# Retiming of the early row-head stages, the SP order of factor stores, and the PE order of the third Strassen product

A Trainium2 kernel in raw Bass, reviewed for correctness before it was run.

## The reference

~~~python
import numpy as np
import jax
import jax.numpy as jnp
def _softmax(x, axis=-1):
    return jax.nn.softmax(x, axis=axis)
def _gelu(x):
    return jax.nn.gelu(x, approximate=True)
def _silu(x):
    return jax.nn.silu(x)
def _sigmoid(x):
    return jax.nn.sigmoid(x)
def _layernorm(x, axis=-1, eps=1e-05):
    m = jnp.mean(x, axis=axis, keepdims=True)
    v = jnp.var(x, axis=axis, keepdims=True)
    return (x - m) / jnp.sqrt(v + eps)
def _scatter_add(tgt, idx, src, axis=0):
    return tgt.at[idx].add(src)
def _segment_sum(src, seg, n):
    return jax.ops.segment_sum(src, seg, n)
kernel_name = 'mk_adj_preln_d1_adj_r2_b2a7dd'
def setup_inputs(seed: int=0):
    np.random.seed(seed)
    _w = jnp.asarray
    def _rec_inputs():
        import jax
        import jax.numpy as jnp
        _gk = jax.random.key(seed)
        x = 7.22e-05 + 1 * jax.random.normal(jax.random.fold_in(_gk, 1), (4096, 512), jnp.float32)
        _a = jax.random.bernoulli(jax.random.fold_in(_gk, 2), 0.00195312, (4096, 4096))
        _a = jnp.logical_or(_a, jnp.swapaxes(_a, -1, -2))
        _a = jnp.logical_or(_a, jnp.eye(4096, dtype=bool))
        _af = _a.astype(jnp.float32)
        adj = _af
        return (x, adj)
    x, adj = _rec_inputs()
    def _L0_gnn_setup():
        import jax, jax.numpy as jnp
        import numpy as np
        N = 4096
        D = 512
        key = jax.random.key(seed)
        ks = jax.random.split(key, 13)
        w_scale = 1.0 / np.sqrt(D)
        inp = {'query': jax.random.normal(ks[0], (N, D), dtype=jnp.float32), 'key': jax.random.normal(ks[1], (N, D), dtype=jnp.float32), 'value': jax.random.normal(ks[2], (N, D), dtype=jnp.float32), 'adj_matrix': jax.random.randint(ks[3], (N, N), 0, 2).astype(jnp.float32), 'Wq': jax.random.normal(ks[4], (D, D), dtype=jnp.float32) * w_scale, 'bq': jax.random.normal(ks[5], (D,), dtype=jnp.float32) * 0.01, 'Wk': jax.random.normal(ks[6], (D, D), dtype=jnp.float32) * w_scale, 'bk': jax.random.normal(ks[7], (D,), dtype=jnp.float32) * 0.01, 'Wv': jax.random.normal(ks[8], (D, D), dtype=jnp.float32) * w_scale, 'bv': jax.random.normal(ks[9], (D,), dtype=jnp.float32) * 0.01, 'Wm': jax.random.normal(ks[10], (D, D), dtype=jnp.float32) * w_scale, 'bm': jax.random.normal(ks[11], (D,), dtype=jnp.float32) * 0.01}
        return inp
    _L0_gnn_all = _L0_gnn_setup()
    _L0_gnn_in = {k: v for k, v in _L0_gnn_all.items() if k in ('key', 'value', 'Wq', 'bq', 'Wk', 'bk', 'Wv', 'bv', 'Wm', 'bm')}
    del _L0_gnn_all
    return {'x': x, 'adj': adj, 'L0_gnn_key': _L0_gnn_in['key'], 'L0_gnn_value': _L0_gnn_in['value'], 'L0_gnn_Wq': _L0_gnn_in['Wq'], 'L0_gnn_bq': _L0_gnn_in['bq'], 'L0_gnn_Wk': _L0_gnn_in['Wk'], 'L0_gnn_bk': _L0_gnn_in['bk'], 'L0_gnn_Wv': _L0_gnn_in['Wv'], 'L0_gnn_bv': _L0_gnn_in['bv'], 'L0_gnn_Wm': _L0_gnn_in['Wm'], 'L0_gnn_bm': _L0_gnn_in['bm']}
def reference(x, adj, L0_gnn_key, L0_gnn_value, L0_gnn_Wq, L0_gnn_bq, L0_gnn_Wk, L0_gnn_bk, L0_gnn_Wv, L0_gnn_bv, L0_gnn_Wm, L0_gnn_bm):
    import jax
    import jax.numpy as jnp
    def _L0_gnn_ref(query, key, value, adj_matrix, Wq, bq, Wk, bk, Wv, bv, Wm, bm):
        import jax, jax.numpy as jnp
        import numpy as np
        N = 4096
        D = 512
        q = query @ Wq.T + bq
        k = key @ Wk.T + bk
        v = value @ Wv.T + bv
        scale = q.shape[0] ** 0.5
        scores = jnp.einsum('nd,md->nm', q, k) / scale
        adj_scores = scores * adj_matrix
        adj_scores = jnp.where(jnp.abs(adj_scores) < 1e-05, -1000000000.0, adj_scores)
        prob = jax.nn.softmax(adj_scores, axis=-1)
        x = jnp.einsum('nm,md->nd', prob, v)
        return x @ Wm.T + bm
    h = jnp.maximum(_layernorm(x, axis=-1), 0.0)
    x = x + _L0_gnn_ref(h, L0_gnn_key, L0_gnn_value, adj, L0_gnn_Wq, L0_gnn_bq, L0_gnn_Wk, L0_gnn_bk, L0_gnn_Wv, L0_gnn_bv, L0_gnn_Wm, L0_gnn_bm)
    return x
_drawn_inputs = setup_inputs
def setup_inputs(seed=0):
    import zlib
    import numpy as np
    out = dict(_drawn_inputs(seed))
    spreads = {}
    factors = {'L0_gnn_bq': 64.0, 'L0_gnn_bk': 64.0, 'L0_gnn_bv': 6.089, 'L0_gnn_bm': 5.69}
    for name, (base, spread) in spreads.items():
        noise = np.random.default_rng([zlib.crc32(name.encode()), seed]).standard_normal(out[name].shape)
        drawn = base * np.exp(spread * noise) if base else spread * noise
        out[name] = jnp.asarray(drawn.astype(out[name].dtype))
    for name, factor in factors.items():
        out[name] = (out[name] * factor).astype(out[name].dtype)
    return out
~~~

## The kernel before

This version passed the check below.

Parts that the change does not touch are left out, as marked.

~~~python
import concourse.bass as bass
from concourse import mybir
from contextlib import ExitStack
def adjacency_attention(nc, x, adj, key, value, Wq, bq, Wk, bk, Wv, bv, Wm, bm, out):
    fp32 = mybir.dt.float32
    fp16 = mybir.dt.float16
    bf16 = mybir.dt.bfloat16
    i32 = mybir.dt.int32
    ALU = mybir.AluOpType
    ACT = mybir.ActivationFunctionType
    X = mybir.AxisListType.X
    ABSMAX = bass.bass_isa.ReduceOp.absmax
    P = 128
    N, D = x.shape
    M = key.shape[0]
    ND = D // P
    CW = 512
    CM = CW // P
    NC = M // CW
    NB = N // P
    STEPS = NB * NC
    PASS = 2 * NC
    NPASS = STEPS // PASS
    LAG_P = 9
    LAG_V = 11
    NPAIR = NC // 2
    ADJ_SLOTS = 2
    EPS = 1e-5
    ROOT = float(N) ** 0.5
    TOP = 8192.0
    TOPQ = TOP / 2
    PSCALE = 16384.0
    EXPONENT = 0x7F800000
    assert ROOT == 64.0 and NC == 8 and N % (2 * P) == 0 and M % CW == 0 and D == 4 * P
    ctx = ExitStack()
    with ctx:
        def sb(name, shape, dt=fp32):
            return ctx.enter_context(nc.sbuf_tensor(name, shape, dt))
        def sem(name):
            return ctx.enter_context(nc.semaphore(name))
# ... lines 41 to 57 left out
        EARLY = {"bqc": ND, "bkc": ND, "bvc": ND, "ksum": NC, "vsum": NC + 2, "wmax": 5, "wpart": 2 * ND, "bdot": ND + 1}
        SMALL = {"ast": 7, "vb": 8, "bn": 6, "mv": 2, "rstd": 3, "qst": 6, "qfirst": 6, "rsum": 3}
# ... lines 60 to 70 left out
        UNITS = [(5, 4), (7, 6)]
        FACTORS = [(w, f) for w in range(len(UNITS)) for f in ("B11", "B21", "B22", "T1", "T2", "T3", "T4")]
        kt = nc.dram_tensor("key_factors", [len(FACTORS), P, 4 * CW], fp16, kind="Internal")
        kst = sb("kst", [P, 7, NPAIR])
        fixed = sb("fixed", [P, 8])
        mhalf, half, hscale, eps, ounit, qk = [fixed[:, k:k + 1] for k in (0, 1, 3, 4, 5, 6)]
        halves, ones, one = fixed[:, 1:3], fixed[:, 7:8], fixed[0:1, 7:8]
        rs = sb("rs", [P, 2, 4, NPAIR])
        unit = sb("unit", [P, 2, NPAIR])
        cmx = sb("cmx", [P, 2, NC])
        smx = sb("smx", [P, 2, 2 * NPAIR + 2])
        psums = sb("psums", [P, 2, NPAIR])
        def bank(name):
            return ctx.enter_context(nc.psum_tensor(name, [P, 512], fp32))
        S = [bank("S0"), bank("S1")]
        R = ctx.enter_context(nc.psum_tensor("R", [P, 4, 512], fp32))
# ... lines 87 to 100 left out
        FIRST_KEYS, ADJ_TURN = 2, 5
        FILLS = ["A"] * ND
# ... lines 103 to 105 left out
        RING = [W[0], O[0], O[1], M0]
        ROUND = {0: [W[0], O[0], O[1], S[0]], 1: [W[0], O[0], O[1], S[0]], 2: [W[0], O[0], O[1], S[1]]}
        B_BANKS = [M1, W[0], O[1], M0]
        def bank_of(n):
            if FILLS[n] == "B":
                return B_BANKS[n - FILLS.index("B")]
            return ROUND.get(n // ND, RING)[n % ND]
        def pair_of_banks(n):
            h = 1 if FILLS[n] == "B" else n % ND // 2
            return R[:, 2 * h:2 * h + 2, :].rearrange("p b n -> p (b n)")
        def last_in_bank(n):
            return max((k for k in range(n) if bank_of(k) is bank_of(n)), default=None)
        def read_by_act(n):
            return FILLS[n] == "Wm^T"
# ... lines 120 to 123 left out
        V_SQUARES = [0, 0, 0, 1, 2, 3, 4, 6, 10]
        V_TILES = [0] * 10 + [4 * n for n in range(1, 9)]
        def v_tiles(s, half):
            if not (isinstance(s.t, int) and s.t < len(V_TILES) - 1):
                return range(0)
            a, b = V_TILES[s.t], V_TILES[s.t + 1]
            middle = (a + b + 1) // 2
            return range(a, middle) if half == 0 else range(middle, b)
        HS = 512.0
        def k_stage(g):
            return Kbuf[:, g * 2048:(g + 1) * 2048].rearrange("p (j d) -> p j d", j=CM)
        def k_pair(g, half, s, n=1):
            at = (g * 2 + half) * ND * CW + s * CW
            return Kbuf[:, :].bitcast(fp16)[:, at:at + n * CW]
        V_PARTS = [(g * CM, CM) for g in range(NC - 1)] + [(M // P - 4, 2), (M // P - 2, 1), (M // P - 1, 1)]
        WM_STEP, SUM_STEP, BIAS_STEP, B_STEPS, B_OUT = 6, 7, 10, {7: 0, 8: 1, 9: 2, 10: 3}, (10, 11)
        VB_LARGEST, VB_SCALES = 8, 9
        V_LOADS = [(2,), (3,), (4, 5), (6, 7, 8, 9)]
        def v_stage(j, n=1):
            if j >= M // P - 2:
                return (xr, osb)[j - (M // P - 2)][:, :]
            return Vbuf[:, (j + 2) * D:(j + 2 + n) * D]
        def v_pair(j, half):
            at = (2 * j + half) * D
            return Vbuf[:, :].bitcast(fp16)[:, at:at + D]
        FIRST_ORDER, SECOND_ORDER = [0, 1, 2, 3, 5, 4, 7, 6], [4, 0, 5, 1, 6, 2, 7, 3]
        SECOND_PROBS = [4, 5, 6, 7, 0, 1, 2, 3]
        UNIT, NU, MAKE_STEP, FIRST = 4, len(UNITS), 19, 4
        RING_Q, MIX_Q = (4, 5, 6), 7
# ... lines 153 to 159 left out
            return z_slot(j // NC % 2, group_at(i, j))
        def probs_of(i, u):
            return z_slot(u // NC % 2, probs_group_at(i, u))
        def ring(q, h, s):
            at = UNIT * 2 * ND * CW + (q * 4 + h * 2 + s) * CW
            return Kbuf[:, :].bitcast(fp16)[:, at:at + CW]
        def ring_slot(q):
            at = UNIT * 2 * ND * CW + q * 4 * CW
            return Kbuf[:, :].bitcast(fp16)[:, at:at + 4 * CW]
        def z_slot(p, g):
            return Zbuf[:, p, g * CW:(g + 1) * CW]
        SUM_U, SUM_W = [z_slot(1, one) for one, _ in UNITS], [z_slot(1, two) for _, two in UNITS]
        FULLS = [z_slot(0, 4), z_slot(0, 5)]
        mixes = Zbuf[:, 0, (NC - 2) * CW:NC * CW]
        qS = ring_slot(MIX_Q).rearrange("p (h s n) -> p h s n", h=2, s=2 * ND)
        XF = W[0]
        CHAIN = {"T1": 3, "T2": 2, "T4": 2, "T3": 3}
        PIECES = [(w, t, s) for w in range(NU) for s in range(2) for t in CHAIN]
        HEAD = {1: (1, 2, 3, 4, 4, 5), 2: (8, 9, 10, 11, 11, 12), 3: (14, 15, 16, 17, 17, 18)}
        def chain_before(m):
            return sum(CHAIN[t] for _, t, _ in PIECES[:m])
        def top_bank(what):
            return {"A": W[1], "VB": O[0]}.get(what, M1)
        def blk(ap, s):
            return ap[:, s * P:(s + 1) * P]
        w_in = [sem(f"w_in{k}") for k in range(ND)]
        m_in, wv_in, bm_in = sem("m_in"), sem("wv_in"), sem("bm_in")
        b_in = sem("b_in")
        k_in = [sem(f"k_in{g}") for g in range(NC)]
        v_in = [sem(f"v_in{g}") for g in range(len(V_PARTS))]
        x_in = sem("x_in")
        x2_in = sem("x2_in")
        adj_in = [sem(f"adj_in{s}") for s in range(ADJ_SLOTS)]
        stored = sem("stored")
        ident_ready = sem("ident_ready")
        bcol_mm, bcol, bdot_ready, w_part = sem("bcol_mm"), sem("bcol"), sem("bdot_ready"), sem("w_part")
        sum_steps, q_sum, w_sum, o_sum = sem("sum_steps"), sem("q_sum"), sem("w_sum"), sem("o_sum")
# ... lines 197 to 235 left out
        q_ready = sem("q_ready")
        scores_done = sem("scores_done")
        z1_ready = sem("z1_ready")
        abs_ready = sem("abs_ready")
# ... lines 240 to 254 left out
        res_ready = sem("res_ready")
        kb_stored, kt_stored = sem("kb_stored"), sem("kt_stored")
        kept_in, kr_in = sem("kept_in"), {q: sem(f"kr_in{q}") for q in RING_Q}
        x_step, kt_hi, kt_lo = sem("x_step"), sem("kt_hi"), sem("kt_lo")
        s_steps, s_made, s_hi, s_ready = sem("s_steps"), sem("s_made"), sem("s_hi"), sem("s_ready")
        unit_mm, p1_ready, mixed, y_ready = sem("unit_mm"), sem("p1_ready"), sem("mixed"), sem("y_ready")
        Q_SMALL = 5
        TOPS = {"A": 1, "K0": 2, "K1": 3, "K2": 4, "K3": 5, "VB": 6}
        KPAIRS = {"K0": (0, 1), "K1": (1, 2), "K2": (2, 3), "K3": (3, 4)}
        def wait(eng, s, v):
            if not (isinstance(v, int) and v <= 0):
                eng.wait_ge(s, v)
        class Step:
            def __init__(self, i, j):
                self.t, self.j, self.c, self.p = PASS * i + j, j, j % NC, (j // NC) % 2
                self.b = 2 * i + j // NC
                fixed = isinstance(i, int)
                t, b = (self.t, self.b) if fixed else (PASS + j, 2 + j // NC)
                late = fixed and i > 0
                self.has_scores = not late or t < STEPS
                self.has_max = t >= 1 and (not late or t - 1 < STEPS)
                self.has_P = t >= LAG_P and (not late or t - LAG_P < STEPS)
                self.has_V = t >= LAG_V and (not late or t - LAG_V < STEPS)
                self.i = i
                def row_at(stage, steady):
                    if fixed and self.t < 21:
                        found = [n + 1 for n in HEAD if HEAD[n][stage] == self.t]
                        return found[0] if found else None
                    if not steady:
                        return None
                    n = self.b + (3 if self.c >= 5 else 2)
                    return n if not late or n <= NB else None
                self.stats = row_at(0, self.c == 5)
                self.halves_h = row_at(1, self.c == 6)
                self.turned = row_at(2, self.c == 7)
                self.projected = row_at(3, self.c == 7)
                self.scaled = row_at(4, j in (0, NC + 4))
                self.halves_q = row_at(5, j in (0, NC + 1))
                self.has_next = not late or b + 1 < NB
                self.has_exp = b >= 1 and (not late or b - 1 < NB)
                self.has_out = b >= 2 and (not late or b - 2 < NB)
                self.more_adj = not late or t + ADJ_SLOTS < STEPS
                self.more_x = self.halves_q is not None and (not late or self.halves_q < NB)
                self.pair = NPAIR * 2 * i + (j - LAG_P) // 2
                self.p_turn = PASS // 2 * i + (j - LAG_P + 1) // 2
                self.p_before = PASS // 2 * i + (j - LAG_P) // 2
                self.v_turn = PASS // 2 * i + (j - LAG_V) // 2
                self.g = group_at(i, j)
                self.in_slot = NC * (j // NC) + (self.g if fixed and i == 1 else (FIRST_ORDER, SECOND_PROBS)[j // NC].index(self.g))
                self.strassen = self.has_scores and (not fixed or i >= FIRST - 1)
                self.unit, self.w = None, 0
                if self.strassen and UNIT <= j < NC:
                    self.w, self.unit = (j - UNIT) // 2, (j - UNIT) % 2
                elif self.strassen and j >= NC and j % 2 == 0:
                    self.w, self.unit = (j - NC) // 4, 2 + (j - NC) // 2 % 2
                self.nth = i - (FIRST - 1)
                self.prefetch = self.strassen and (not fixed or i < NPASS - 1)
                self.making = self.t - MAKE_STEP if fixed and MAKE_STEP - 1 <= self.t < MAKE_STEP + 2 * len(PIECES) else None
                self.adj_n = (PASS // ADJ_SLOTS) * i + j // ADJ_SLOTS
        def by_pool(j):
# ... lines 315 to 318 left out
        LAST = LAG_V + 5
        SECOND_ROW = 9
# ... lines 321 to 338 left out
        def rows_p(s):
            if spare(s.t - LAG_P):
                return qT[:, (s.j - LAG_P) % 2, :, :, :].rearrange("p h s n -> p h (s n)")
            return osb[:, :].bitcast(fp16).rearrange("p (h n) -> p h n", h=2) if second(s) else ph[:, :, :]
        def run(engine, step):
# ... lines 344 to 355 left out
        def _(sp):
# ... lines 357 to 371 left out
            def load_factor(what, q):
                sp.dma_start(ring_slot(q), kt[FACTORS.index(what), :, :]).then_inc(kr_in[q] if q in kr_in else kept_in, 16)
            def h_T(s):
                wait(sp, h_split, s.turned - 1)
# ... lines 376 to 390 left out
            def step(s):
                rows = row[:, :, :].rearrange("p h d -> p (h d)")
                if s.turned is not None and not (isinstance(s.t, int) and s.t < PASS):
                    h_T(s)
                if s.strassen and s.j == 5:
                    wait(sp, scores_done, s.t)
                    load_factor((1, "B21"), 4)
                if s.strassen and s.j == 6:
                    wait(sp, unit_mm, 6 * s.nth + 3)
                    load_factor((1, "T1"), 5)
                    wait(sp, scores_done, s.t)
                    load_factor((1, "B22"), 6)
                if s.strassen and s.j == 7:
                    sp.wait_ge(kt_stored, 16 * 2 * len(PIECES))
                    wait(sp, scores_done, s.t)
                    load_factor((0, "T3"), 4)
                if s.strassen and s.j == 8:
                    wait(sp, scores_done, s.t)
                    load_factor((1, "T3"), 6)
                if s.strassen and s.j == 9:
                    wait(sp, scores_done, s.t)
                    load_factor((1, "T4"), 4)
                if s.has_scores and s.more_adj:
                    wait(sp, z1_ready, s.t + 1)
                    sp.sem_inc(slot_seen, 1)
                    load_adj(s.b + (s.c + ADJ_SLOTS) // NC, group_at(s.i, s.j + ADJ_SLOTS), s.j % ADJ_SLOTS)
                if s.turned is not None and isinstance(s.t, int) and s.t < PASS:
                    h_T(s)
                if s.has_P:
                    u = s.j - LAG_P
                    wait(sp, p_lo, s.t - LAG_P + 1)
                    sp.sem_inc(split_seen, 1)
                    turn = s.t - LAG_P
                    if not isinstance(s.t, int) or turn < STEPS - NC:
                        wait(sp, pv_done, s.t - LAG_P - 1)
                    elif turn >= STEPS - NC + 2:
                        wait(sp, pv_done, turn - 3)
                    sp.sem_inc(slot_seen, 1)
                    sp.dma_start_transpose(slot_of(turn, u % 2).rearrange("p h m n -> p (h m) n"),
                                           rows_p(s).rearrange("p h n -> p (h n)"))\
                        .then_inc(pT_spare[u % 2] if spare(turn) else pT_in[u % 2], 16)
                if s.c == 4 and s.has_out and not last_out(s):
                    wait(sp, o_split, s.b - 1)
                    sp.sem_inc(split_seen, 1)
                    if s.has_next:
                        wait(sp, qp_done, s.b + 2)
                        sp.sem_inc(slot_seen, 1)
                    sp.dma_start_transpose(ho[:, :, :, :].rearrange("p h s n -> p (h s) n"), rows).then_inc(o_in, 16)
                if s.halves_q is not None:
                    wait(sp, q_split, s.halves_q - 1)
                    sp.sem_inc(split_seen, 1)
                    wait(sp, scores_done, NC * (s.halves_q - 2))
                    sp.sem_inc(slot_seen, 1)
                    sp.dma_start_transpose(qT[:, 1 - s.p, :, :, :].rearrange("p h s n -> p (h s) n"), rows).then_inc(q_in, 16)
                    if s.more_x:
                        sp.dma_start(xq[:, :], x[bass.ds(s.halves_q * P, P), :]).then_inc(x_in, 16)
                first_out = isinstance(s.t, int) and s.b == 2
                if s.c == first_out and s.has_out:
                    o = s.b - 2
                    if first_out:
                        in_pairs(sp, M // P - 2)
                    wait(sp, stored, 16 * o)
                    sp.dma_start(xr[:, :], x[bass.ds(o * P, P), :]).then_inc(x2_in, 16)
                if isinstance(s.t, int) and s.t < len(V_LOADS):
                    load_values(V_LOADS[s.t])
                if s.making is not None:
                    if s.making in (1, 3, 5, 7, 9, 11):
                        w, k = divmod(s.making // 2, 3)
                        factor, g, at = (("B11", UNITS[w][0], 0), ("B21", UNITS[w][0], 2), ("B22", UNITS[w][1], 2))[k]
                        raw = Kbuf[:, :].bitcast(fp16)[:, g * 2 * ND * CW:(g + 1) * 2 * ND * CW]\
                            .rearrange("p (h n) -> p h n", h=2)[:, :, at * CW:(at + 2) * CW]
                        sp.dma_start(kt[FACTORS.index((w, factor)), :, :].rearrange("p (h n) -> p h n", h=2), raw).then_inc(kb_stored, 16)
                    if s.making >= 0:
                        (w, t, part), half = PIECES[s.making // 2], s.making % 2
                        dst = kt[FACTORS.index((w, t)), :, :].rearrange("p (h s n) -> p h s n", h=2, s=2)
                        sp.wait_ge(kt_lo, s.making + 1)
                        sp.dma_start(dst[:, :, part, half * 256:(half + 1) * 256], tb[:, :, :]).then_inc(kt_stored, 16)
                kept = [(0, "B11"), (0, "T2"), (1, "B11"), (1, "T2")]
                if isinstance(s.t, int) and s.t in (43, 44, 45, 48):
                    k = (43, 44, 45, 48).index(s.t)
                    if k == 0:
                        sp.wait_ge(kb_stored, 16 * 3 * NU)
                        sp.wait_ge(x_step, chain_before(8))
                        sp.wait_ge(scores_done, 43)
                    sp.wait_ge(kt_stored, 16 * (28 if k == 3 else 16))
                    load_factor(kept[k], k)
                if isinstance(s.t, int) and s.t in (49, 50, 51):
                    if s.t == 49:
                        sp.wait_ge(x_step, chain_before(16))
                        sp.wait_ge(scores_done, 47)
                    load_factor((0, ("B21", "T1", "B22")[s.t - 49]), RING_Q[s.t - 49])
                if s.strassen and s.j == 7:
                    wait(sp, unit_mm, 6 * s.nth + 6)
                    load_factor((0, "T4"), 5)
                if s.prefetch and s.j in (13, 14, 15):
                    wait(sp, scores_done, s.t)
                    load_factor((0, ("T1", "B22", "B21")[s.j - 13]), (5, 6, 4)[s.j - 13])
                if s.c == 7 and s.has_out:
# ... lines 489 to 499 left out
        def _(pool):
# ... lines 501 to 541 left out
            def root_of(what):
                pool.wait_ge(wide_done, TOPS[what])
                nc.gpsimd.tensor_tensor(gmax[0:1, 5:6], gmax[0:1, 2:3] if what == "VB" else gmax[0:1, 6:7], half[0:1, :], ALU.pow)\
                    .then_inc(top_ready, 1)
            def first_row_units(k):
                pool.wait_ge(k_small, 4 * (k + 1))
                pool.wait_ge(q_small, Q_SMALL)
                pool.wait_ge(mix_ready, 1)
                nc.gpsimd.tensor_scalar(unit[:, 0, k:k + 1], kst[:, 5, k:k + 1], qfirst[:, 2:3], None, ALU.mult)
                nc.gpsimd.tensor_scalar(rs[:, 0, 0, k:k + 1], kst[:, 3, k:k + 1], qfirst[:, 3:4], None, ALU.mult).then_inc(first_units, 1)
                pool.wait_ge(first_units, 2 * k + 1)
# ... lines 553 to 579 left out
            def step(s):
# ... lines 581 to 613 left out
                if isinstance(s.t, int) and s.t == STEPS - PASS:
                    pool.wait_ge(kt_stored, 16 * 2 * len(PIECES))
                    identity(2)
                if s.c == 2 and s.has_out:
# ... lines 618 to 623 left out
        def _(pe):
            def split_product(ps, lhs, rhs, start, stop, added=False):
                nc.tensor.matmul(ps, lhs[0], rhs[0], start=start, stop=False, skip_group_check=added)
                nc.tensor.matmul(ps, lhs[0], rhs[1], start=False, stop=False, skip_group_check=added)
# ... lines 628 to 644 left out
            def transpose_q():
# ... lines 646 to 648 left out
                last.then_inc(qTp_done, 1)
            def flat_max(what, part, cols):
                pe.wait_ge(part_max, TOPS[what])
                if what == "VB":
                    pe.wait_ge(start_dve, reads(last_fill(NC - 1), False))
                M1 = top_bank(what)
                for c in range(cols):
# ... lines 656 to 685 left out
            def product_b(k):
                if k == 0:
                    pe.wait_ge(start_act, ND)
                    pe.wait_ge(wv_in, 16)
                    pe.wait_ge(start_dve, reads(last_fill(NC - 1), False))
                for s in range(ND):
                    last = nc.tensor.matmul(bank_of(fill + s)[:, :], Wv_sb[:, k, s * P:(s + 1) * P], WmT[:, k, :],
# ... lines 693 to 700 left out
            def transpose_wm():
                pe.wait_ge(m_in, 16)
                wmv = Wm_sb.rearrange("f s (e k) -> f s k e", k=ND)
                for k in range(ND):
# ... lines 705 to 707 left out
                    filled(last)
            def sum_over_partitions(ps, part):
                return nc.tensor.matmul(ps, ones.to_broadcast([P, P]), part, start=True, stop=True)
            def out_bias():
                pe.wait_ge(o_sum, 1)
# ... lines 713 to 764 left out
            sum_over_partitions(wrow[:, :], sum_w).then_inc(aside_mm, 1)
            def unit_product(ps, lhs, q, start):
                for f in range(2):
                    last = split_product(ps[:, :], [lhs[:, h, f, :] for h in range(2)], [ring(q, h, f) for h in range(2)],
                                         start and f == 0, f == 1, added=not start)
                return last
            def step(s):
                if s.has_scores:
                    if s.c == 0:
                        if isinstance(s.t, int) and s.t == 0:
                            pe.wait_ge(q_ready, 1)
                        wait(pe, q_in, 16 * s.b)
                    if isinstance(s.t, int) and s.t < NC:
                        pe.wait_ge(start_dve, reads(last_fill(s.t), False))
                    if s.unit is None:
                        wait(pe, z1_ready, s.t - 1)
                        for f in range(ND):
                            last = split_product(S[s.j % 2][:, :], [qT[:, s.p, h, f, :] for h in range(2)],
                                                 [k_pair(s.g, h, f) for h in range(2)], f == 0, f == ND - 1)
                        last.then_inc(scores_done, 1)
                    elif s.unit == 0:
                        wait(pe, z1_ready, s.t - 1)
                        pe.wait_ge(kept_in, 16 * 4)
                        unit_product(S[s.j % 2], qT[:, 0, :, 0:2, :], 2 * s.w, True).then_inc(unit_mm, 1)
                        pe.wait_ge(kt_lo, 2 * len(PIECES))
                        wait(pe, s_ready, s.nth + 1)
                        unit_product(W[0], qS[:, :, 2:4, :], 2 * s.w + 1, True).then_inc(unit_mm, 1)
                        wait(pe, kr_in[4], 64 * s.nth + 16 * (s.w + 1))
                        wait(pe, p1_ready, NU * s.nth + s.w + 1)
                        unit_product(S[s.j % 2], qT[:, 0, :, 2:4, :], 4, False).then_inc(scores_done, 1)
                    elif s.unit == 1:
                        wait(pe, z1_ready, s.t - 1)
                        wait(pe, kr_in[5], 48 * s.nth + 16 * (s.w + 1))
                        unit_product(S[s.j % 2], qS[:, :, 0:2, :], 5, True).then_inc(unit_mm, 1)
                    elif s.unit == 2:
                        if s.w == 0:
                            wait(pe, kr_in[4], 64 * s.nth + 48)
                        else:
                            wait(pe, z1_ready, s.t - 1)
                            wait(pe, kr_in[6], 48 * s.nth + 48)
                        unit_product((W[0], S[0])[s.w], qS[:, :, 4:6, :], (4, 6)[s.w], True).then_inc(scores_done, 1)
                    else:
                        wait(pe, z1_ready, s.t - 1)
                        if s.w == 0:
                            wait(pe, kr_in[5], 48 * s.nth + 48)
                        else:
                            wait(pe, kr_in[4], 64 * s.nth + 64)
                        unit_product((W[0], S[0])[s.w], qT[:, 1, :, 2:4, :], (5, 4)[s.w], False).then_inc(scores_done, 1)
                if isinstance(s.t, int):
                    if s.t == 0:
# ... lines 815 to 831 left out
                    if s.t == VB_LARGEST:
                        flat_max("VB", wmax[:, 2:5], 3)
                if s.has_V:
                    jw = s.j - LAG_V
                    if isinstance(s.t, int) and s.t - LAG_V >= STEPS - NC:
                        landed(pe, s.t - LAG_V, jw % 2, 1)
                    else:
                        wait(pe, pT_in[jw % 2], 16 * (s.v_turn + 1))
                    if jw % NC == 0:
                        wait(pe, o_split, s.b - 2)
                        if isinstance(s.t, int) and s.t < LAG_V + PASS:
                            pe.wait_ge(bias_read, 1)
                            if s.t > LAG_V:
                                pe.wait_ge(start_dve, reads(len(FILLS) - 1, False))
                    if isinstance(s.t, int) and s.t < LAG_V + NC:
                        for m in range(CM):
                            in_pairs(pe, (s.t - LAG_V) * CM + m)
                    for m in range(CM):
                        if s.unit == 1 and m == CM - 1:
                            wait(pe, mixed, 2 * NU * s.nth + 2 * s.w + 2)
                            wait(pe, kr_in[6], 48 * s.nth + 16 * (s.w + 1))
                            unit_product(S[s.j % 2], qS[:, :, 6:8, :], 6, False).then_inc(scores_done, 1)
                        tile = probs_group_at(s.i, jw) * CM + m
                        last = split_product(O[(jw // NC) % 2][:, :], [slot_of(s.t - LAG_V, jw % 2)[:, h, m, :] for h in range(2)],
                                             [v_pair(tile, h) for h in range(2)],
                                             jw % NC == 0 and m == 0, jw % NC == NC - 1 and m == CM - 1)
                    last.then_inc(pv_done, 1)
                if s.projected is not None:
                    if isinstance(s.t, int) and s.t < NC:
                        pe.wait_ge(k_small, 4 * NPAIR)
                    elif isinstance(s.t, int) and s.t < PASS:
                        pe.wait_ge(start_dve, reads(FILLS.index("B"), False))
                    project_q(s.projected, s.projected - 4)
                if s.c == 3 and s.has_out and last_out(s):
                    pe.wait_ge(ident_ready, 4)
                    for f in range(ND):
                        pe.wait_ge(last_row, f // 2 + 1)
# ... lines 869 to 891 left out
        def _(act):
# ... lines 893 to 898 left out
            def q_high(n, p):
                wait(act, qTp_done, n)
                nc.scalar.activation(qT[:, p, 0, :, :].rearrange("p s n -> p (s n)"), M0[:, :], ACT.Copy).then_inc(q_hi, 1)
            fill = 0
            def high_of(dst, scale):
                nonlocal fill
                act.wait_ge(start_mm, fill + 1)
                nc.scalar.activation(dst, bank_of(fill)[:, :], ACT.Copy, scale=scale).then_inc(start_hi, 1)
                fill += 1
            def high_of_pair(dst, scale):
                nonlocal fill
                nc.scalar.activation(dst, pair_of_banks(fill), ACT.Copy, scale=scale).then_inc(start_hi, 2)
                fill += 2
            def key_high(g):
# ... lines 913 to 983 left out
            def step(s):
                if s.unit == 0:
                    wait(act, unit_mm, 6 * s.nth + 3 * s.w + 1)
                    wait(act, p_lo, PASS * (s.i - 1) + NC + 2 * s.w + 2)
                    nc.scalar.activation(SUM_U[s.w], S[s.j % 2][:, :], ACT.Copy).then_inc(p1_ready, 1)
                if s.has_P:
                    u = s.j - LAG_P
# ... lines 991 to 1001 left out
                if s.making is not None and s.making >= 0:
                    half = s.making % 2
                    act.wait_ge(x_step, chain_before(s.making // 2 + 1))
                    wait(act, kt_stored, 16 * s.making)
                    nc.scalar.activation(tb[:, 0, :], XF[:, half * 256:(half + 1) * 256], ACT.Copy).then_inc(kt_hi, 1)
                if isinstance(s.t, int):
                    if s.t == WM_STEP:
# ... lines 1009 to 1028 left out
                if s.strassen and s.j == 2:
                    act.wait_ge(x_step, chain_before(len(PIECES)))
                    wait(act, scores_done, PASS * s.i)
                    wait(act, s_made, s.nth + 1)
                    nc.scalar.activation(qS[:, 0, :, :].rearrange("p s n -> p (s n)"), mixes, ACT.Copy).then_inc(s_hi, 1)
# ... lines 1034 to 1064 left out
        def _(dve):
# ... lines 1066 to 1114 left out
            def q_low(n, p):
                wait(dve, q_hi, n)
                nc.vector.tensor_tensor(qT[:, p, 1, :, :].rearrange("p s n -> p (s n)"), M0[:, :],
                                        qT[:, p, 0, :, :].rearrange("p s n -> p (s n)"), ALU.subtract).then_inc(q_ready, 1)
            def widest(what, cols):
                n = TOPS[what]
# ... lines 1121 to 1255 left out
            def make_factor(m):
                w, t, f = PIECES[m]
                b11, b12, b21, b22 = [[k_pair(g, h, f + at) for h in range(2)] for at in (0, 2) for g in UNITS[w]]
                terms = {"T1": [(b12[0], b11[0], ALU.subtract), (None, b12[1], ALU.add), (None, b11[1], ALU.subtract)],
                         "T2": [(b22[0], None, ALU.subtract), (None, b22[1], ALU.add)],
                         "T4": [(b21[0], None, ALU.subtract), (None, b21[1], ALU.add)],
                         "T3": [(b22[0], b12[0], ALU.subtract), (None, b22[1], ALU.add), (None, b12[1], ALU.subtract)]}
                wait(dve, kt_lo, 2 * m)
                for k, (first, second, op) in enumerate(terms[t]):
                    wait(dve, x_step, chain_before(m) + k)
                    nc.vector.tensor_tensor(XF[:, :], XF[:, :] if first is None else first,
                                            XF[:, :] if second is None else second, op).then_inc(x_step, 1)
            def tile_max(s):
                if s.has_max:
# ... lines 1270 to 1276 left out
                    if s.c == 0:
# ... lines 1278 to 1280 left out
                        wait(dve, exp_done, NPAIR * (s.b - 2))
                        nc.vector.tensor_copy(smx[:, q, NPAIR:2 * NPAIR], unit[:, q, :]).then_inc(smax_ready, 1)
                        wait(dve, rowmax_ready, 3 * s.b - 2)
                        nc.vector.tensor_tensor(smx[:, q, 0:NPAIR], smx[:, q, 0:NPAIR], unit[:, q, :], ALU.mult).then_inc(rowmax_ready, 1)
                        wait(dve, rowmax_ready, 3 * s.b - 1)
                        nc.vector.tensor_reduce(smx[:, q, 2 * NPAIR:2 * NPAIR + 1], smx[:, q, 0:NPAIR], X, ALU.max).then_inc(rowmax_ready, 1)
# ... lines 1287 to 1289 left out
            def step(s):
                r = s.p
                z = tile_of(s.i, s.j)
                if s.unit == 0:
                    wait(dve, p1_ready, NU * s.nth + s.w + 1)
                    wait(dve, unit_mm, 6 * s.nth + 3 * s.w + 2)
                    nc.vector.tensor_tensor(SUM_U[s.w], W[0][:, :], SUM_U[s.w], ALU.add).then_inc(mixed, 1)
                if s.unit == 1:
                    wait(dve, unit_mm, 6 * s.nth + 3 * s.w + 3)
                    wait(dve, drop_ready, s.t)
                    wait(dve, p_lo, PASS * (s.i - 1) + NC + 2 * s.w + 1)
                    wait(dve, mixed, 2 * NU * s.nth + 2 * s.w + 1)
                    nc.vector.tensor_tensor(SUM_W[s.w], S[s.j % 2][:, :], SUM_U[s.w], ALU.add).then_inc(mixed, 1)
                    tile_max(s)
                if s.has_scores:
# ... lines 1305 to 1311 left out
                    if isinstance(s.t, int) and s.t == NC + NC // 2:
                        dve.wait_ge(o_sum, 1)
                    wait(dve, scores_done, s.t + 1)
                    wait(dve, adj_in[s.j % ADJ_SLOTS], 16 * (s.adj_n + 1))
                    wait(dve, p_lo, s.t - PASS - s.j + s.in_slot + 1)
# ... lines 1317 to 1322 left out
                    else:
                        late = (W[0], S[0])[s.w]
                        bank, other = ((S[s.j % 2], SUM_U[s.w]), (late, SUM_W[s.w]), (late, SUM_U[s.w]))[s.unit - 1]
                        wait(dve, mixed, 2 * NU * s.nth + 2 * s.w + 2)
                        nc.vector.scalar_tensor_tensor(out=z, in0=bank[:, :], scalar=shift, in1=other,
                                                       op0=ALU.add, op1=ALU.add).then_inc(y_ready, 1)
                        wait(dve, y_ready, 3 * NU * s.nth + (s.w + 1 if s.unit == 1 else NU * (1 + s.w) + s.unit - 1))
                        nc.vector.tensor_tensor(z, z, adjb[:, s.j % ADJ_SLOTS, :], ALU.mult).then_inc(z1_ready, 1)
                if s.unit != 1:
# ... lines 1332 to 1353 left out
                if s.making is not None and s.making >= 0:
                    dve.wait_ge(kt_hi, s.making + 1)
                    half = s.making % 2
                    nc.vector.tensor_tensor(tb[:, 1, :], XF[:, half * 256:(half + 1) * 256], tb[:, 0, :], ALU.subtract).then_inc(kt_lo, 1)
                if isinstance(s.t, int) and s.t < NC - FIRST_KEYS:
                    key_low(s.t + FIRST_KEYS)
# ... lines 1360 to 1455 left out
_INS = ["x", "adj", "L0_gnn_key", "L0_gnn_value", "L0_gnn_Wq", "L0_gnn_bq", "L0_gnn_Wk", "L0_gnn_bk",
        "L0_gnn_Wv", "L0_gnn_bv", "L0_gnn_Wm", "L0_gnn_bm"]
_OUTS = [((4096, 512), "float32")]
def kernel(**inputs):
# ... lines 1460 to 1465 left out
    for name in _INS:
        a = _np.ascontiguousarray(inputs[name])
        arrays[f"in_{name}_dram"] = a
        args.append(nc.dram_tensor(f"in_{name}_dram", a.shape, _mybir.dt.from_np(a.dtype), kind="ExternalInput").ap())
    for i, (shape, dtype) in enumerate(_OUTS):
        dt = _mybir.dt.from_np(_np.dtype(dtype))
        args.append(nc.dram_tensor(f"out_{i}_dram", shape, dt, kind="ExternalOutput").ap())
# ... lines 1473 to 1476 left out
~~~

## The change

The change extends the hand-written `HEAD` table to three more query rows, so that their statistics, projection, unit scaling and splitting run at chosen steps while the key factors are being made. The factor store on the SP queue moves ahead of the output and query transposes, so `tb` is released sooner. On the PE, the third product of unit 0 moves into the probability-times-value loop, so one value tile's matmuls cover the wait for ACT's copy of the first product.

~~~diff
--- before.py
+++ after.py
@@ -174,9 +174,10 @@
         qS = ring_slot(MIX_Q).rearrange("p (h s n) -> p h s n", h=2, s=2 * ND)
         XF = W[0]
         CHAIN = {"T1": 3, "T2": 2, "T4": 2, "T3": 3}
         PIECES = [(w, t, s) for w in range(NU) for s in range(2) for t in CHAIN]
-        HEAD = {1: (1, 2, 3, 4, 4, 5), 2: (8, 9, 10, 11, 11, 12), 3: (14, 15, 16, 17, 17, 18)}
+        HEAD = {1: (1, 2, 3, 4, 4, 5), 2: (8, 9, 10, 11, 11, 12), 3: (14, 15, 16, 17, 17, 18),
+                4: (21, 22, 23, 24, 24, 25), 5: (29, 30, 31, 32, 32, 33), 6: (37, 38, 39, 40, 40, 41)}
         def chain_before(m):
             return sum(CHAIN[t] for _, t, _ in PIECES[:m])
         def top_bank(what):
             return {"A": W[1], "VB": O[0]}.get(what, M1)
@@ -276,9 +277,9 @@
                 self.has_P = t >= LAG_P and (not late or t - LAG_P < STEPS)
                 self.has_V = t >= LAG_V and (not late or t - LAG_V < STEPS)
                 self.i = i
                 def row_at(stage, steady):
-                    if fixed and self.t < 21:
+                    if fixed and self.t < 42:
                         found = [n + 1 for n in HEAD if HEAD[n][stage] == self.t]
                         return found[0] if found else None
                     if not steady:
                         return None
@@ -428,8 +429,14 @@
                     sp.sem_inc(slot_seen, 1)
                     sp.dma_start_transpose(slot_of(turn, u % 2).rearrange("p h m n -> p (h m) n"),
                                            rows_p(s).rearrange("p h n -> p (h n)"))\
                         .then_inc(pT_spare[u % 2] if spare(turn) else pT_in[u % 2], 16)
+                if s.making is not None:
+                    if s.making >= 0:
+                        (w, t, part), half = PIECES[s.making // 2], s.making % 2
+                        dst = kt[FACTORS.index((w, t)), :, :].rearrange("p (h s n) -> p h s n", h=2, s=2)
+                        sp.wait_ge(kt_lo, s.making + 1)
+                        sp.dma_start(dst[:, :, part, half * 256:(half + 1) * 256], tb[:, :, :]).then_inc(kt_stored, 16)
                 if s.c == 4 and s.has_out and not last_out(s):
                     wait(sp, o_split, s.b - 1)
                     sp.sem_inc(split_seen, 1)
                     if s.has_next:
@@ -459,13 +466,8 @@
                         factor, g, at = (("B11", UNITS[w][0], 0), ("B21", UNITS[w][0], 2), ("B22", UNITS[w][1], 2))[k]
                         raw = Kbuf[:, :].bitcast(fp16)[:, g * 2 * ND * CW:(g + 1) * 2 * ND * CW]\
                             .rearrange("p (h n) -> p h n", h=2)[:, :, at * CW:(at + 2) * CW]
                         sp.dma_start(kt[FACTORS.index((w, factor)), :, :].rearrange("p (h n) -> p h n", h=2), raw).then_inc(kb_stored, 16)
-                    if s.making >= 0:
-                        (w, t, part), half = PIECES[s.making // 2], s.making % 2
-                        dst = kt[FACTORS.index((w, t)), :, :].rearrange("p (h s n) -> p h s n", h=2, s=2)
-                        sp.wait_ge(kt_lo, s.making + 1)
-                        sp.dma_start(dst[:, :, part, half * 256:(half + 1) * 256], tb[:, :, :]).then_inc(kt_stored, 16)
                 kept = [(0, "B11"), (0, "T2"), (1, "B11"), (1, "T2")]
                 if isinstance(s.t, int) and s.t in (43, 44, 45, 48):
                     k = (43, 44, 45, 48).index(s.t)
                     if k == 0:
@@ -788,11 +790,8 @@
                         unit_product(S[s.j % 2], qT[:, 0, :, 0:2, :], 2 * s.w, True).then_inc(unit_mm, 1)
                         pe.wait_ge(kt_lo, 2 * len(PIECES))
                         wait(pe, s_ready, s.nth + 1)
                         unit_product(W[0], qS[:, :, 2:4, :], 2 * s.w + 1, True).then_inc(unit_mm, 1)
-                        wait(pe, kr_in[4], 64 * s.nth + 16 * (s.w + 1))
-                        wait(pe, p1_ready, NU * s.nth + s.w + 1)
-                        unit_product(S[s.j % 2], qT[:, 0, :, 2:4, :], 4, False).then_inc(scores_done, 1)
                     elif s.unit == 1:
                         wait(pe, z1_ready, s.t - 1)
                         wait(pe, kr_in[5], 48 * s.nth + 16 * (s.w + 1))
                         unit_product(S[s.j % 2], qS[:, :, 0:2, :], 5, True).then_inc(unit_mm, 1)
@@ -846,8 +845,12 @@
                     if isinstance(s.t, int) and s.t < LAG_V + NC:
                         for m in range(CM):
                             in_pairs(pe, (s.t - LAG_V) * CM + m)
                     for m in range(CM):
+                        if s.unit == 0 and m == 1:
+                            wait(pe, kr_in[4], 64 * s.nth + 16 * (s.w + 1))
+                            wait(pe, p1_ready, NU * s.nth + s.w + 1)
+                            unit_product(S[s.j % 2], qT[:, 0, :, 2:4, :], 4, False).then_inc(scores_done, 1)
                         if s.unit == 1 and m == CM - 1:
                             wait(pe, mixed, 2 * NU * s.nth + 2 * s.w + 2)
                             wait(pe, kr_in[6], 48 * s.nth + 16 * (s.w + 1))
                             unit_product(S[s.j % 2], qS[:, :, 6:8, :], 6, False).then_inc(scores_done, 1)
~~~

## The check

The check is the build for the chip, then a run in the instruction-level simulator with its race detector on. The run must end, and the outputs must be finite and agree with the reference within bounds. The ways it can end:

A. it passes
B. a data race: two accesses to the same memory (SBUF, PSUM or DRAM) that nothing orders, a PSUM bank conflict among them
C. a semaphore race: a wait that different increments can meet, or an increment or clear that is not ordered with a wait and can change what the wait sees
D. deadlock or hang: instructions wait on each other for ever, whether the build finds the cycle, the simulator stops, or the run times out
E. NaN or inf turns up in an output or on the way
F. wrong values: finite, but they differ from the reference by more than the check allows
G. a read of memory that was never written or still holds another tile's data, or an access out of bounds
H. the build refuses the kernel: no space, an operand or instruction that the hardware rules do not allow, or a check of the builder such as low-precision accumulation
I. the chip stops the program with an error

## The review, before the run

**PE, unit 0.** The third product now runs at `m == 1` of the value loop.
- It exists only under `s.has_V`. Unit 0 occurs at j = 4 and 6 of passes i >= 3, so t >= 52, and `has_V` holds whenever `has_scores` does. One `scores_done` per step is kept.
- The S bank is still protected by `wait(pe, p1_ready, NU * s.nth + s.w + 1)` after ACT's read. The value matmuls go to O, another bank, so no `start` flag clears S's bits.
- The value loop at step t needs `pT_in` for turn t-11, which SP issues at step t-2. That transpose needs nothing from `scores_done` t+1, so there is no cycle.
- `kr_in[4]` counts 16, 32, 48, 64 over a pass, as before. The reload at j = 5 still waits for `scores_done` s.t, which covers the moved read.

**SP, factor store.** `sp.wait_ge(kt_lo, s.making + 1)` now precedes the o and q transposes and the x loads.
- DVE produces that `kt_lo` in the same step, from `x_step`, `kt_hi` and the previous `kt_stored`.
- The q transpose at t = 25, 33, 41 feeds scores at 32, 40, 48. The `x` prefetches feed stats at 29, 37, 45.
- The adjacency load and the probability transpose stay in front of the wait.
- A cycle would need DVE or ACT to depend, before its making block, on something that SP issues behind this wait, such as this step's `o_in`. That code is not shown, but it looks unlikely.
- `tb` reuse still rests on `wait(act, kt_stored, 16 * s.making)`.

**Row heads.** Rows are the `HEAD` key plus one, so the new entries are rows 5, 6 and 7. Old times against new:
- Row 5: projected 23 to 24, scaled 28 to 24, halves_q stays 25.
- Row 6: projected 31 to 32, scaled stays 32, halves_q 32 to 33.
- Row 7: projected 39 to 40, scaled 44 to 40, halves_q stays 41.

The qT slots agree. At t = 25, 33, 41, `1 - s.p` is 0, 1, 0, and `scores_done` of 24, 32, 40 frees each slot. The `qp_done` wait at c == 4 (counts 5, 6, 7 at t = 28, 36, 44) is met by the new projections.

**The cutoff.** The table now rules only `if fixed and self.t < 42`; from 42 on, the steady rule applies.
- `self.scaled = row_at(4, j in (0, NC + 4))` fires at j = 12.
- In pass i = 2 that is t = 44, with b = 5 and c = 4.
- `n = self.b + (3 if self.c >= 5 else 2)` then gives 7.
- `HEAD[6][4] = 40` has already given row 7 its scaled stage at t = 40.

Row 7 is therefore scaled twice. The other stages hand over cleanly: stats at 45, halves_h at 46, turned and projected at 47, halves_q at 48, all for row 8. The old cutoff of 21 left no such overlap, because row 4 had no steady event after t = 16.

**What the duplicate does.** The body of the scaled stage is hidden. The first-row version, `first_row_units`, writes `unit` and `rs` from `kst` and the q statistics, increments a counter, then waits on its own counter (`pool.wait_ge(first_units, 2 * k + 1)`) before a further operation. If the steady version counts by row in the same way:
- At t = 44 its own intermediate wait is already met by the t = 40 increments, so the dependent operation can start before the write it reads has landed.
- The counter then runs one row ahead for good, so readers of later units pass one row early.

The Trainium skill's GPSIMD Engine Reference says consecutive Pool instructions give no barrier between the Q7 cores. Its VectorE page says the DRAIN does not make a same-engine read-after-write safe either. A self-wait met by stale counts is therefore a real hole on VectorE, and on Pool where the read takes partitions that a different Q7 core wrote.

Extra increments cannot make a `wait_ge` hang. The recomputed numbers may be the same, so the race detector should speak before the values do. A stage without counters, or one ordered through other semaphores, could survive.

**Least trusted:** `self.t < 42` together with `HEAD[6]`, at t = 44.

Shapes, dtypes and numerics are unchanged.

A 0.11, B 0.66, C 0.06, D 0.07, E 0.01, F 0.06, G 0.01, H 0.01, I 0.01

Forecast: B

## The result

The version failed with a data race.

~~~text
RaceCondition: Single-core race (core 0)
READ(rs) without proper synchronization with prior op WRITE(rs) which is DVE instruction #566, but this READ is only synchronized with DVE instructions through #563.
Prior Instruction I-7394 : DVE TensorScalarPtr out=[dt.float32@rs_set:[[32, 128], [1, 4]]] in=[dt.float32@kst_set+12:[[28, 128], [1, 4]], dt.float32@small_set+29:[[41, 128], [1, 1]]] op0=AluOpType.mult reverse0=False op1=AluOpType.bypass reverse1=False apply_transpose=False is_tensor_scalar_addr=False is_scalar_tensor_tensor=False is_tensor_tensor_scan=False negate_second_output=False  update:S[units_ready]++1
Current Instruction I-7397 : DVE TensorScalarPtr wait:S[mix_ready]>=7 out=[dt.float32@rs_set+12:[[32, 128], [1, 4]]] in=[dt.float32@rs_set:[[32, 128], [1, 4]], dt.float32@small_set+31:[[41, 128], [1, 1]], 0.015625] op0=AluOpType.mult reverse0=False op1=AluOpType.mult reverse1=False apply_transpose=False is_tensor_scalar_addr=False is_scalar_tensor_tensor=False is_tensor_tensor_scan=False negate_second_output=False 
~~~

## The repair

A later version passed the same check. Against the failing version:

~~~diff
--- before.py
+++ after.py
@@ -170,19 +170,19 @@
             return Zbuf[:, p, g * CW:(g + 1) * CW]
         SUM_U, SUM_W = [z_slot(1, one) for one, _ in UNITS], [z_slot(1, two) for _, two in UNITS]
         FULLS = [z_slot(0, 4), z_slot(0, 5)]
         mixes = Zbuf[:, 0, (NC - 2) * CW:NC * CW]
         qS = ring_slot(MIX_Q).rearrange("p (h s n) -> p h s n", h=2, s=2 * ND)
         XF = W[0]
         CHAIN = {"T1": 3, "T2": 2, "T4": 2, "T3": 3}
         PIECES = [(w, t, s) for w in range(NU) for s in range(2) for t in CHAIN]
         HEAD = {1: (1, 2, 3, 4, 4, 5), 2: (8, 9, 10, 11, 11, 12), 3: (14, 15, 16, 17, 17, 18),
-                4: (21, 22, 23, 24, 24, 25), 5: (29, 30, 31, 32, 32, 33), 6: (37, 38, 39, 40, 40, 41)}
+                4: (21, 22, 23, 24, 24, 25), 5: (29, 30, 31, 32, 32, 33), 6: (37, 38, 39, 40, None, 41)}
         def chain_before(m):
             return sum(CHAIN[t] for _, t, _ in PIECES[:m])
         def top_bank(what):
             return {"A": W[1], "VB": O[0]}.get(what, M1)
         def blk(ap, s):
             return ap[:, s * P:(s + 1) * P]
         w_in = [sem(f"w_in{k}") for k in range(ND)]
         m_in, wv_in, bm_in = sem("m_in"), sem("wv_in"), sem("bm_in")
         b_in = sem("b_in")
~~~

## Why

**The fault.** Row 7's scaled stage is emitted twice. `row_at` reads the hand-written table only under `if fixed and self.t < 42`, and from step 42 the steady rule decides. The failing version lists row 7 as `6: (37, 38, 39, 40, 40, 41)`. A table key is the row number minus one, so stage 4 (`scaled`) returns 7 at t = 40.

The steady rule for that stage is `self.scaled = row_at(4, j in (0, NC + 4))`. With `NC` = 8 it fires at j = 0 and j = 12. In pass i = 2, j = 12 is t = 16·2 + 12 = 44, which is past the cutoff. There `self.b` = 2·2 + 12//8 = 5 and `self.c` = 4. So `n = self.b + (3 if self.c >= 5 else 2)` gives 7 again.

No other stage overlaps. After step 42 the steady rule first gives row 8: stats at 45, halves_h at 46, turned and projected at 47, halves_q at 48. The old cutoff of 21 was safe because row 4's last steady event would have been at t = 16, and the next scaled event, at t = 28, is row 5.

**From the duplicate to the message.** The write is a DVE product into `rs_set` at offset 0. Its second operand is `small_set+29`, and it increments `units_ready`. The read takes those same four columns of `rs_set` and writes offset 12. With `rs` shaped `[P, 2, 4, NPAIR]`, these are `rs[:, 0, 0, :]` and `rs[:, 0, 3, :]`. Both lie in parity slot 0, which odd rows use. The read waits for `mix_ready` 7, and the first-row code waits for 1, which fits row 7.

Both instructions are on DVE, so the second needs a semaphore wait on the first. A wait on `units_ready` numbered by row is met by the increments that row 7 already made at t = 40. It then orders nothing at t = 44. The checker's message fits this: the read is synchronised with DVE only through #563, while the write is #566.

**The repair.** It changes one entry: `6: (37, 38, 39, 40, None, 41)`. The test `HEAD[n][stage] == self.t` is never true for `None`, so t = 40 emits no scaled stage. Row 7 is then scaled once, by the steady rule at t = 44, which is where the version before the change had it. Each row again contributes its increments once, and the count matches the row number. That removes the cause rather than silencing the check.

Raising the cutoff to 45 and keeping the entry at 40 should also give one emission, since no other stage fires at steps 42 to 44 (not run).

**What has nothing to do with it.** The repaired version keeps the earlier `kt_stored` store on the SP queue, the third product inside the PE value loop, and the new rows 5 and 6. It passes the same check.

**What is not settled.** The steady body of the scaled stage is left out, so the exact `units_ready` count it waits for is inferred. The message does not name the step. That it is t = 44 rests on the counts above, on `mix_ready` 7, and on the one-entry repair.

## On a chip

Harm is plausible but not shown: the Trainium skill's page "VectorE: DVE Perf Modes" says a same-engine read-after-write with no semaphore can read stale data, though one intervening DVE operation removed the effect in its measurements. At t = 44 the stale bytes may equal the new ones, because row 7 is being recomputed. If, as inferred, `units_ready` then stays one row ahead, later rows' waits would pass early and could use another row's values (not run).

## The review in hindsight

The forecast was right, and so was the cause. The deciding step was to evaluate the steady rule just past the new cutoff instead of stopping at the table. "In pass i = 2 that is t = 44, with b = 5 and c = 4" gives row 7, which `HEAD[6][4] = 40` had already scaled. The review then ran the same handover for the other stages and for the old cutoff of 21, which isolated a single entry.

The step from a repeated stage to letter B was also sound. The steady body was hidden, so the review took `first_row_units` as the pattern: write, count, wait on one's own counter, read. It argued that the wait "is already met by the t = 40 increments". The message shows that pair on `rs`, on DVE rather than Pool, and the review had covered both engines. Its remark that extra increments cannot hang a `wait_ge` kept D low for a good reason. There is no real flaw to name.

## What to carry to other kernels

When a hand-written schedule hands over to a periodic rule at a cutoff, list for every stage the last table event and the first periodic event past the cutoff, and check that each item occurs exactly once. Stages that fire at different steps of a pass need not share one clean cutoff: here five handed over cleanly at 42 and one did not. A stage emitted twice leaves the counters it increments ahead, so a wait numbered by item can be met by the earlier copy's increments. On VectorE, program order alone does not replace that wait.
